# A small extra GpSimd instruction ahead of the normalise groups and the indirect-DMA groups, with its own SBUF tile and semaphore

A Trainium2 kernel in raw Bass, reviewed for correctness before it was run.

## The reference

~~~python
import numpy as np
import jax
import jax.numpy as jnp
def _softmax(x, axis=-1):
    return jax.nn.softmax(x, axis=axis)
def _gelu(x):
    return jax.nn.gelu(x, approximate=True)
def _silu(x):
    return jax.nn.silu(x)
def _sigmoid(x):
    return jax.nn.sigmoid(x)
def _layernorm(x, axis=-1, eps=1e-05):
    m = jnp.mean(x, axis=axis, keepdims=True)
    v = jnp.var(x, axis=axis, keepdims=True)
    return (x - m) / jnp.sqrt(v + eps)
def _scatter_add(tgt, idx, src, axis=0):
    return tgt.at[idx].add(src)
def _segment_sum(src, seg, n):
    return jax.ops.segment_sum(src, seg, n)
kernel_name = 'mk_vit_tower_d2_tok_img512_r4_03a5ab'
def setup_inputs(seed: int=0):
    np.random.seed(seed)
    _w = jnp.asarray
    def _rec_inputs():
        import jax
        import jax.numpy as jnp
        _rk = jax.random.key(seed)
        x = -0.000356955 + 1 * jax.random.normal(jax.random.fold_in(_rk, 1), (64, 3, 224, 224), jnp.float32)
        return x
    x = _rec_inputs()
    def _L0_tok_setup():
        import jax, jax.numpy as jnp
        import numpy as np
        P = 16
        SHIFT = P // 2
        EPS = 1e-05
        def _shift2d(img, dy, dx):
            H, W = (img.shape[2], img.shape[3])
            pad = ((0, 0), (0, 0), (max(dy, 0), max(-dy, 0)), (max(dx, 0), max(-dx, 0)))
            z = jnp.pad(img, pad)
            return z[:, :, max(-dy, 0):max(-dy, 0) + H, max(-dx, 0):max(-dx, 0) + W]
        def _patchify(img):
            B, C, H, W = img.shape
            nH, nW = (H // P, W // P)
            t = img.reshape(B, C, nH, P, nW, P).transpose(0, 2, 4, 1, 3, 5)
            return t.reshape(B, nH * nW, C * P * P)
        key = jax.random.key(seed)
        ks = jax.random.split(key, 8)
        B, C, H, Wd = (128, 3, 224, 224)
        embed_dim = 128
        d_main = embed_dim // 2
        d_shift = embed_dim // 8
        fan_in = C * P * P
        std = 0.02
        x = jax.random.normal(ks[0], (B, C, H, Wd), dtype=jnp.float32)
        W_main = jax.random.normal(ks[1], (d_main, fan_in), dtype=jnp.float32) * std
        b_main = jnp.zeros((d_main,), dtype=jnp.float32)
        W_sx = jax.random.normal(ks[2], (d_shift, fan_in), dtype=jnp.float32) * std
        b_sx = jnp.zeros((d_shift,), dtype=jnp.float32)
        W_sy = jax.random.normal(ks[3], (d_shift, fan_in), dtype=jnp.float32) * std
        b_sy = jnp.zeros((d_shift,), dtype=jnp.float32)
        ln_g = jnp.ones((embed_dim,), dtype=jnp.float32)
        ln_b = jnp.zeros((embed_dim,), dtype=jnp.float32)
        return {'x': x, 'W_main': W_main, 'b_main': b_main, 'W_sx': W_sx, 'b_sx': b_sx, 'W_sy': W_sy, 'b_sy': b_sy, 'ln_g': ln_g, 'ln_b': ln_b}
    _L0_tok_all = _L0_tok_setup()
    _L0_tok_in = {k: v for k, v in _L0_tok_all.items() if k in ('W_main', 'b_main', 'W_sx', 'b_sx', 'W_sy', 'b_sy', 'ln_g', 'ln_b')}
    del _L0_tok_all
    def _L0_attn_setup():
        import math
        import jax, jax.numpy as jnp
        import numpy as np
        INPUT_DIM = 128
        HIDDEN_DIM = 128
        BATCH = 8
        SEQ_LEN = 1024
        def _xavier(key, shape):
            fan_out, fan_in = shape
            limit = math.sqrt(6.0 / (fan_in + fan_out))
            return jax.random.uniform(key, shape, jnp.float32, -limit, limit)
        key = jax.random.key(seed)
        kx, kA, kB, kC, kD, kWg = jax.random.split(key, 6)
        return {'x': jax.random.normal(kx, (BATCH, SEQ_LEN, INPUT_DIM), jnp.float32), 'A': jax.random.uniform(kA, (HIDDEN_DIM,), jnp.float32, 0.8, 0.95), 'B': _xavier(kB, (HIDDEN_DIM, INPUT_DIM)), 'C': _xavier(kC, (HIDDEN_DIM, HIDDEN_DIM)), 'D': _xavier(kD, (HIDDEN_DIM, INPUT_DIM)), 'Wg': _xavier(kWg, (HIDDEN_DIM, INPUT_DIM)), 'bias_h': jnp.zeros((HIDDEN_DIM,), jnp.float32), 'bias_y': jnp.zeros((HIDDEN_DIM,), jnp.float32)}
    _L0_attn_all = _L0_attn_setup()
    _L0_attn_in = {k: v for k, v in _L0_attn_all.items() if k in ('A', 'B', 'C', 'D', 'Wg', 'bias_h', 'bias_y')}
    del _L0_attn_all
    def _L0_ffn_setup():
        import jax, jax.numpy as jnp
        import numpy as np
        MARK_AX = 0
        OP_MUL = 1
        OPCODE_BASE = 2
        ALU_LO, ALU_HI = (64, 80)
        AX_CARRY_LO, AX_CARRY_HI = (96, 112)
        OUTPUT_LO, OUTPUT_HI = (128, 144)
        NIB_A, NIB_B, RESULT, OP_START = (0, 1, 2, 3)
        GE_DIM = 160
        N_POS = 8
        N_LAYERS = 7
        OPCODE = 27
        def _decode_nibble(x16):
            return jnp.argmax(x16 > 0.5, axis=-1).astype(x16.dtype)
        key = jax.random.key(seed)
        k1, k2, k3 = jax.random.split(key, 3)
        x_bd = jax.random.uniform(k1, (4, 2048, 128), dtype=jnp.float32)
        W = jax.random.normal(k2, (N_LAYERS, GE_DIM, GE_DIM), dtype=jnp.float32) * 0.05
        b = jax.random.normal(k3, (N_LAYERS, GE_DIM), dtype=jnp.float32) * 0.01
        return {'x_bd': x_bd, 'W': W, 'b': b}
    _L0_ffn_all = _L0_ffn_setup()
    _L0_ffn_in = {k: v for k, v in _L0_ffn_all.items() if k in ('W', 'b')}
    del _L0_ffn_all
    def _L1_attn_setup():
        import jax, jax.numpy as jnp
        import numpy as np
        B, T, I, H, O = (32, 128, 128, 256, 128)
        key = jax.random.key(seed)
        ks = jax.random.split(key, 7)
        s_ih = 1.0 / np.sqrt(H)
        s_lin = 1.0 / np.sqrt(H)
        return {'x': jax.random.normal(ks[0], (B, T, I), dtype=jnp.float32), 'W_ih': jax.random.uniform(ks[1], (H, I), jnp.float32, -s_ih, s_ih), 'W_hh': jax.random.uniform(ks[2], (H, H), jnp.float32, -s_ih, s_ih), 'b_ih': jax.random.uniform(ks[3], (H,), jnp.float32, -s_ih, s_ih), 'b_hh': jax.random.uniform(ks[4], (H,), jnp.float32, -s_ih, s_ih), 'W_out': jax.random.uniform(ks[5], (O, H), jnp.float32, -s_lin, s_lin), 'b_out': jax.random.uniform(ks[6], (O,), jnp.float32, -s_lin, s_lin)}
    _L1_attn_all = _L1_attn_setup()
    _L1_attn_in = {k: v for k, v in _L1_attn_all.items() if k in ('W_ih', 'W_hh', 'b_ih', 'b_hh', 'W_out', 'b_out')}
    del _L1_attn_all
    def _L1_ffn_setup():
        import jax, jax.numpy as jnp
        import numpy as np
        B, N, D, E = (8, 2048, 128, 8)
        H = 2 * D
        key = jax.random.key(seed)
        ks = jax.random.split(key, 7)
        s = 0.02
        return {'x': jax.random.normal(ks[0], (B, N, D), dtype=jnp.float32), 'W1': jax.random.normal(ks[1], (E, D, H), dtype=jnp.float32) * s, 'b1': jnp.zeros((E, H), dtype=jnp.float32), 'W2': jax.random.normal(ks[2], (E, H, D), dtype=jnp.float32) * s, 'b2': jnp.zeros((E, D), dtype=jnp.float32), 'Wg': jax.random.normal(ks[3], (D, E), dtype=jnp.float32) * s, 'bg': jnp.zeros((E,), dtype=jnp.float32)}
    _L1_ffn_all = _L1_ffn_setup()
    _L1_ffn_in = {k: v for k, v in _L1_ffn_all.items() if k in ('W1', 'b1', 'W2', 'b2', 'Wg', 'bg')}
    del _L1_ffn_all
    return {'x': x, 'L0_tok_W_main': _L0_tok_in['W_main'], 'L0_tok_b_main': _L0_tok_in['b_main'], 'L0_tok_W_sx': _L0_tok_in['W_sx'], 'L0_tok_b_sx': _L0_tok_in['b_sx'], 'L0_tok_W_sy': _L0_tok_in['W_sy'], 'L0_tok_b_sy': _L0_tok_in['b_sy'], 'L0_tok_ln_g': _L0_tok_in['ln_g'], 'L0_tok_ln_b': _L0_tok_in['ln_b'], 'L0_attn_A': _L0_attn_in['A'], 'L0_attn_B': _L0_attn_in['B'], 'L0_attn_C': _L0_attn_in['C'], 'L0_attn_D': _L0_attn_in['D'], 'L0_attn_Wg': _L0_attn_in['Wg'], 'L0_attn_bias_h': _L0_attn_in['bias_h'], 'L0_attn_bias_y': _L0_attn_in['bias_y'], 'L0_ffn_W': _L0_ffn_in['W'], 'L0_ffn_b': _L0_ffn_in['b'], 'L1_attn_W_ih': _L1_attn_in['W_ih'], 'L1_attn_W_hh': _L1_attn_in['W_hh'], 'L1_attn_b_ih': _L1_attn_in['b_ih'], 'L1_attn_b_hh': _L1_attn_in['b_hh'], 'L1_attn_W_out': _L1_attn_in['W_out'], 'L1_attn_b_out': _L1_attn_in['b_out'], 'L1_ffn_W1': _L1_ffn_in['W1'], 'L1_ffn_b1': _L1_ffn_in['b1'], 'L1_ffn_W2': _L1_ffn_in['W2'], 'L1_ffn_b2': _L1_ffn_in['b2'], 'L1_ffn_Wg': _L1_ffn_in['Wg'], 'L1_ffn_bg': _L1_ffn_in['bg']}
def reference(x, L0_tok_W_main, L0_tok_b_main, L0_tok_W_sx, L0_tok_b_sx, L0_tok_W_sy, L0_tok_b_sy, L0_tok_ln_g, L0_tok_ln_b, L0_attn_A, L0_attn_B, L0_attn_C, L0_attn_D, L0_attn_Wg, L0_attn_bias_h, L0_attn_bias_y, L0_ffn_W, L0_ffn_b, L1_attn_W_ih, L1_attn_W_hh, L1_attn_b_ih, L1_attn_b_hh, L1_attn_W_out, L1_attn_b_out, L1_ffn_W1, L1_ffn_b1, L1_ffn_W2, L1_ffn_b2, L1_ffn_Wg, L1_ffn_bg):
    import jax
    import jax.numpy as jnp
    def _L0_tok_ref(x, W_main, b_main, W_sx, b_sx, W_sy, b_sy, ln_g, ln_b):
        import jax, jax.numpy as jnp
        import numpy as np
        P = 16
        SHIFT = P // 2
        EPS = 1e-05
        def _shift2d(img, dy, dx):
            H, W = (img.shape[2], img.shape[3])
            pad = ((0, 0), (0, 0), (max(dy, 0), max(-dy, 0)), (max(dx, 0), max(-dx, 0)))
            z = jnp.pad(img, pad)
            return z[:, :, max(-dy, 0):max(-dy, 0) + H, max(-dx, 0):max(-dx, 0) + W]
        def _patchify(img):
            B, C, H, W = img.shape
            nH, nW = (H // P, W // P)
            t = img.reshape(B, C, nH, P, nW, P).transpose(0, 2, 4, 1, 3, 5)
            return t.reshape(B, nH * nW, C * P * P)
        def proj(img, W, b):
            return jnp.einsum('bnf,of->bno', _patchify(img), W) + b
        main = proj(x, W_main, b_main)
        xl = proj(_shift2d(x, 0, -SHIFT), W_sx, b_sx)
        xr = proj(_shift2d(x, 0, SHIFT), W_sx, b_sx)
        yu = proj(_shift2d(x, -SHIFT, 0), W_sy, b_sy)
        yd = proj(_shift2d(x, SHIFT, 0), W_sy, b_sy)
        tok = jnp.concatenate([main, xl, xr, yu, yd], axis=-1)
        mu = jnp.mean(tok, axis=-1, keepdims=True)
        var = jnp.mean(jnp.square(tok - mu), axis=-1, keepdims=True)
        return (tok - mu) * jax.lax.rsqrt(var + EPS) * ln_g + ln_b
    def _L0_attn_ref(x, A, B, C, D, Wg, bias_h, bias_y):
        import math
        import jax, jax.numpy as jnp
        import numpy as np
        INPUT_DIM = 128
        HIDDEN_DIM = 128
        BATCH = 8
        SEQ_LEN = 1024
        def _xavier(key, shape):
            fan_out, fan_in = shape
            limit = math.sqrt(6.0 / (fan_in + fan_out))
            return jax.random.uniform(key, shape, jnp.float32, -limit, limit)
        hidden_dim = A.shape[0]
        g = jnp.clip(jax.nn.sigmoid(jnp.einsum('bti,hi->bth', x, Wg)), 0.05, 0.95)
        xB = jnp.einsum('bti,hi->bth', x, B)
        a_coef = 1.0 - g * (1.0 - A)
        b_coef = g * (xB + bias_h)
        def step(h, ab):
            a_t, b_t = ab
            h = a_t * h + b_t
            return (h, h)
        h0 = jnp.zeros((x.shape[0], hidden_dim), x.dtype)
        _, hs = jax.lax.scan(step, h0, (jnp.swapaxes(a_coef, 0, 1), jnp.swapaxes(b_coef, 0, 1)))
        hs = jnp.swapaxes(hs, 0, 1)
        scale = 1.0 / math.sqrt(hidden_dim)
        y = (jnp.einsum('bth,oh->bto', hs, C) + jnp.einsum('bti,hi->bth', x, D) + bias_y) * scale
        return y
    def _L0_ffn_ref(x_bd, W, b):
        import jax, jax.numpy as jnp
        import numpy as np
        MARK_AX = 0
        OP_MUL = 1
        OPCODE_BASE = 2
        ALU_LO, ALU_HI = (64, 80)
        AX_CARRY_LO, AX_CARRY_HI = (96, 112)
        OUTPUT_LO, OUTPUT_HI = (128, 144)
        NIB_A, NIB_B, RESULT, OP_START = (0, 1, 2, 3)
        GE_DIM = 160
        N_POS = 8
        N_LAYERS = 7
        OPCODE = 27
        def _decode_nibble(x16):
            return jnp.argmax(x16 > 0.5, axis=-1).astype(x16.dtype)
        B, S, D = x_bd.shape
        mask = (x_bd[..., MARK_AX] >= 0.5) & (x_bd[..., OP_MUL] >= 0.5)
        a_lo = _decode_nibble(x_bd[..., ALU_LO:ALU_LO + 16])
        a_hi = _decode_nibble(x_bd[..., ALU_HI:ALU_HI + 16])
        b_lo = _decode_nibble(x_bd[..., AX_CARRY_LO:AX_CARRY_LO + 16])
        b_hi = _decode_nibble(x_bd[..., AX_CARRY_HI:AX_CARRY_HI + 16])
        op_val = x_bd[..., OPCODE_BASE + OPCODE]
        x_ge = jnp.zeros((B, S, N_POS, GE_DIM), dtype=x_bd.dtype)
        x_ge = x_ge.at[..., 0, NIB_A].set(a_lo)
        x_ge = x_ge.at[..., 1, NIB_A].set(a_hi)
        x_ge = x_ge.at[..., 0, NIB_B].set(b_lo)
        x_ge = x_ge.at[..., 1, NIB_B].set(b_hi)
        x_ge = x_ge.at[..., :, OP_START + OPCODE].set(op_val[..., None])
        h = x_ge
        for i in range(N_LAYERS):
            h = jnp.einsum('bspd,ed->bspe', h, W[i]) + b[i]
            if i < N_LAYERS - 1:
                h = jax.nn.relu(h)
        res_lo = jnp.clip(jnp.round(h[..., 0, RESULT]), 0, 15).astype(jnp.int32)
        res_hi = jnp.clip(jnp.round(h[..., 1, RESULT]), 0, 15).astype(jnp.int32)
        m = mask[..., None].astype(x_bd.dtype)
        add_lo = 2.0 * jax.nn.one_hot(res_lo, 16, dtype=x_bd.dtype) * m
        add_hi = 2.0 * jax.nn.one_hot(res_hi, 16, dtype=x_bd.dtype) * m
        out = x_bd.at[..., OUTPUT_LO:OUTPUT_LO + 16].add(add_lo)
        out = out.at[..., OUTPUT_HI:OUTPUT_HI + 16].add(add_hi)
        return out
    def _L1_attn_ref(x, W_ih, W_hh, b_ih, b_hh, W_out, b_out):
        import jax, jax.numpy as jnp
        import numpy as np
        B, T, I, H, O = (32, 128, 128, 256, 128)
        xp = jnp.einsum('bti,hi->bth', x, W_ih) + b_ih + b_hh
        h0 = jnp.zeros((x.shape[0], W_hh.shape[0]), dtype=x.dtype)
        def step(h, xp_t):
            h = jax.nn.relu(xp_t + h @ W_hh.T)
            return (h, h)
        _, hs = jax.lax.scan(step, h0, jnp.swapaxes(xp, 0, 1))
        hs = jnp.swapaxes(hs, 0, 1)
        return jnp.einsum('bth,oh->bto', hs, W_out) + b_out
    def _L1_ffn_ref(x, W1, b1, W2, b2, Wg, bg):
        import jax, jax.numpy as jnp
        import numpy as np
        B, N, D, E = (8, 2048, 128, 8)
        H = 2 * D
        Bs, Ns, Ds = x.shape
        xf = x.reshape(Bs * Ns, Ds)
        logits = xf @ Wg + bg
        idx = jnp.argmax(logits, axis=-1)
        out = jnp.zeros_like(xf)
        num_experts = W1.shape[0]
        for e in range(num_experts):
            h = jax.nn.relu(xf @ W1[e] + b1[e])
            y = h @ W2[e] + b2[e]
            out = jnp.where((idx == e)[:, None], y, out)
        return out.reshape(Bs, Ns, Ds)
    h = _L0_tok_ref(x, L0_tok_W_main, L0_tok_b_main, L0_tok_W_sx, L0_tok_b_sx, L0_tok_W_sy, L0_tok_b_sy, L0_tok_ln_g, L0_tok_ln_b)
    h = h + _L0_attn_ref(_layernorm(h, axis=-1), L0_attn_A, L0_attn_B, L0_attn_C, L0_attn_D, L0_attn_Wg, L0_attn_bias_h, L0_attn_bias_y)
    h = h + _L0_ffn_ref(_layernorm(h, axis=-1), L0_ffn_W, L0_ffn_b)
    h = h + _L1_attn_ref(_layernorm(h, axis=-1), L1_attn_W_ih, L1_attn_W_hh, L1_attn_b_ih, L1_attn_b_hh, L1_attn_W_out, L1_attn_b_out)
    h = h + _L1_ffn_ref(_layernorm(h, axis=-1), L1_ffn_W1, L1_ffn_b1, L1_ffn_W2, L1_ffn_b2, L1_ffn_Wg, L1_ffn_bg)
    return h
_drawn_inputs = setup_inputs
def setup_inputs(seed=0):
    import zlib
    import numpy as np
    out = dict(_drawn_inputs(seed))
    spreads = {'L0_tok_b_main': (0.0, 0.1),
     'L0_tok_b_sx': (0.0, 0.1),
     'L0_tok_b_sy': (0.0, 0.1),
     'L0_tok_ln_g': (1.0, 0.2),
     'L0_tok_ln_b': (0.0, 0.1),
     'L0_attn_bias_h': (0.0, 0.1),
     'L0_attn_bias_y': (0.0, 0.752),
     'L1_ffn_b1': (0.0, 0.75),
     'L1_ffn_b2': (0.0, 0.1),
     'L1_ffn_bg': (0.0, 0.1)}
    factors = {'L1_attn_b_ih': 6.742, 'L1_attn_b_hh': 6.475, 'L1_attn_b_out': 2.823, 'L1_ffn_W1': 2.704}
    for name, (base, spread) in spreads.items():
        noise = np.random.default_rng([zlib.crc32(name.encode()), seed]).standard_normal(out[name].shape)
        drawn = base * np.exp(spread * noise) if base else spread * noise
        out[name] = jnp.asarray(drawn.astype(out[name].dtype))
    for name, factor in factors.items():
        out[name] = (out[name] * factor).astype(out[name].dtype)
    return out
~~~

## The kernel before

This version passed the check below.

Parts that the change does not touch are left out, as marked.

~~~python
from contextlib import ExitStack
import concourse.bass as bass
import numpy as np
from concourse import mybir
F32 = mybir.dt.float32
BF16 = mybir.dt.bfloat16
U32 = mybir.dt.uint32
I32 = mybir.dt.int32
ALU = mybir.AluOpType
ACT = mybir.ActivationFunctionType
AX = mybir.AxisListType
P = 128
B, SIDE, PATCH = 64, 14, 16
ROW = B * SIDE
HALF = ROW // 2
TILES = ROW // P
KC = 3 * PATCH * PATCH // P
PADDED = B * (SIDE + 1)
GROUP = 4
NE = 8
TOKENS = SIDE * ROW
TS = 256
MT = TS // P
CAP = TOKENS + TS
NTILES = (TOKENS + NE * (TS - 1)) // TS
WIDE = 2 * P + 4
WEXP = 4 * P + 4
NBUF = 4
NOWHERE = 60000.0
EPS = 1e-5
HSCALE = float(P) ** -0.5
SPANS = ((0, 4), (4, TILES))
V_TOKB, V_A, V_BH, V_BY, V_BO, NVEC = range(6)
LOOP = (2, 8)
LINKS = 43
PLAN = [
# ... lines 37 to 51 left out
JOBS = {"e": (2, 1), "gates": (4, 1), "o": (2, -1), "h4": (2, -1), "y": (2, 1), "h2": (2, 1),
        "d": (2, 2), "z5": (2, -1), "logits": (1, -1), "z3": (2, 1), "prefix": (1, -1),
        "project0": (1, 4), "project1": (1, 4)}
GENERAL = 4
# ... lines 56 to 77 left out
TURNS = bank_turns()
def build(nc, x, w_tok, w_attn, vectors, rows_gb, w_ih, w_hh, w_out, b_rnn, w_gate, b_gate,
          ident, first_ids, triangle, experts, places, out):
    with ExitStack() as ctx:
        def sb(name, shape, dt=F32):
            return ctx.enter_context(nc.sbuf_tensor(name, shape, dt))
        def psum(name):
            return ctx.enter_context(nc.psum_tensor(name, [P, 512], F32))
        def sem(name):
            return ctx.enter_context(nc.semaphore(name))
# ... lines 88 to 97 left out
        wih = sb("wih", [P, 2, P])
        whh = sb("whh", [P, 2, 2, P])
        whhp = [sb(f"whhp{i}", [P, 2, 2, P], BF16) for i in range(3)]
        wout = sb("wout", [P, 2, P])
        wgate = sb("wgate", [P, NE])
        bgate = sb("bgate", [P, NE])
        eye = sb("eye", [P, P])
        tri32 = sb("tri32", [P, P])
        tri = sb("tri", [P, P], BF16)
        ones = sb("ones", [P, P], BF16)
        region = sb("region", [P, NE])
        free = sb("free", [P, NE])
        ids = sb("ids", [P, TILES])
        rank = sb("rank", [P, NE])
        minus_half = sb("minus_half", [P, TILES])
        zeros = sb("zeros", [P, PADDED])
        xs = [sb(f"xs{i}", [P, KC, ROW]) for i in range(2)]
        yp = [sb(f"yp{i}", [P, 1 + PADDED]) for i in range(2)]
        sh = [sb(f"sh{i}", [P, PADDED]) for i in range(2)]
        tok = [sb(f"tok{i}", [P, ROW]) for i in range(2)]
        tokT = sb("tokT", [P, TILES, P])
        h1 = sb("h1", [P, TILES, P])
        z1 = sb("z1", [P, TILES, P])
        z1f = sb("z1f", [P, ROW])
        gate = sb("gate", [P, ROW])
        inp = sb("inp", [P, ROW])
        first_term = sb("first_term", [P, B])
        hs = [sb(f"hs{i}", [P, ROW]) for i in range(2)]
        ys = sb("ys", [P, ROW])
        h2 = sb("h2", [P, TILES, P])
        h3 = [sb(f"h3_{i}", [P, TILES, P]) for i in range(2)]
        z3 = sb("z3", [P, TILES, P])
        z3f = sb("z3f", [P, ROW])
        hr = [sb(f"hr{i}", [P, SIDE, 2, B]) for i in range(2)]
        hparts = [sb(f"hparts{i}", [P, 3, 2, B], BF16) for i in range(2)]
        rest = sb("rest", [P, 2, B])
        os_ = sb("os", [P, ROW])
        zh = [sb(f"zh{i}", [P, TILES, WIDE]) for i in range(2)]
        z5f = sb("z5f", [P, ROW])
        lg = sb("lg", [P, TILES, NE])
        lmax = sb("lmax", [P, TILES])
        onehot = sb("onehot", [P, TILES, NE])
        onehotb = sb("onehotb", [P, TILES * NE], BF16)
        place = sb("place", [P, TILES, NE])
        placef = sb("placef", [P, TILES])
        placeu = [sb(f"placeu{i}", [P, TILES], U32) for i in range(2)]
        pad = sb("pad", [P, MT, WIDE])
        tilex = sb("tilex", [1, NTILES, NE])
        tab = {n: t[0:1, 0:NTILES * NE].rearrange("p (t e) -> p t e", e=NE)
               for n, t in (("a", gate), ("b", inp))}
        row8 = {n: sb("row8_" + n, [1, NE]) for n in ("count", "tiles", "ends", "starts", "one")}
        row8i = sb("row8i", [1, NE], I32)
        tilef = {n: sb("tilef_" + n, [1, NTILES]) for n in ("place", "expert", "any")}
        tileu = {n: sb("tileu_" + n, [1, NTILES], U32) for n in ("place", "expert")}
        freeu = sb("freeu", [1, NE], U32)
        rows = [sb(f"rows{i}", [P, MT, WIDE]) for i in range(NBUF)]
        wexp = [sb(f"wexp{i}", [P, WEXP]) for i in range(NBUF)]
        fin = [xs[0][:, i, 0:TS].rearrange("p (m f) -> p m f", f=P) for i in range(NBUF)]
        hid = [xs[0][:, NBUF + i, 0:2 * TS].rearrange("p (m f) -> p m f", m=2) for i in range(2)]
        zt = [xs[1][:, i, 0:TS] for i in range(2)]
        yt = [xs[1][:, 2 + i, 0:TS] for i in range(2)]
        fid = [sb(f"fid{i}", [P, MT], U32) for i in range(NBUF)]
        stats = {k: sb("stats_" + k, [P, TILES, 6]) for k in ("tok", "h1", "h2", "h4")}
        mv = {k: sb("mv_" + k, [P, TILES, 2]) for k in ("tok", "h1", "h2", "h4")}
        rstd = {k: sb("rstd_" + k, [P, TILES]) for k in ("tok", "h1", "h2", "h4", "h3")}
        veps = {k: sb("veps_" + k, [P, TILES]) for k in ("tok", "h1", "h2", "h4", "h3")}
        k2 = sb("k2", [P, TILES])
        mr = sb("mr", [P, TILES])
        s3 = sb("s3", [P, TILES])
        scratch = sb("scratch", [P, 1])
        bank = [psum(f"bank{i}") for i in range(GENERAL)]
        pbank = [psum(f"pbank{i}") for i in range(2)]
        rbank = [psum(f"rbank{i}") for i in range(2)]
        weights_in = sem("weights_in")
        consts_done = sem("consts_done")
        x_in = [sem("x_in0"), sem("x_in1")]
        shifts_in = [sem("shifts_in0"), sem("shifts_in1")]
        did = {p: sem("did_" + p) for p in JOBS}
        left = {p: sem("left_" + p) for p in JOBS}
        tok_done = sem("tok_done")
        stepped = sem("stepped")
        state_done = sem("state_done")
        part_done = [sem(f"part_done{i}") for i in range(3)]
        split_done = sem("split_done")
        bparts_in = sem("bparts_in")
        xp_done = sem("xp_done")
        v = {n: sem("v_" + n) for n in ("ln1", "h2", "z3", "logits", "place")}
        pool_done = {n: sem("pool_" + n) for n in ("tok", "h1", "affine", "h2", "h3", "h4")}
        n_tok = sem("n_tok")
        z5_done = sem("z5_done")
        n1_done, h1_done = sem("n1_done"), sem("h1_done")
        scattered = [sem("scattered0"), sem("scattered1")]
        tables_done, pads_in = sem("tables_done"), sem("pads_in")
        tile_in = [sem(f"tile_in{i}") for i in range(NBUF)]
        t_z, t_zt, t_h, t_hid, t_hid1, t_y, t_yt, t_o, t_fin = (
            sem("t_" + n) for n in ("z", "zt", "h", "hid", "hid1", "y", "yt", "o", "fin"))
        out_done = [sem(f"out_done{i}") for i in range(NBUF)]
        sig_done = sem("sig_done")
        scan_done = sem("scan_done")
        h4_stats = sem("h4_stats")
        dve_chain = sem("dve_chain")
        t_ids = sem("t_ids")
        scratched = sem("scratched")
        def wv(i):
            return vec[:, i:i + 1]
        def slot(eng, s, piece, before_step):
            for j, group in enumerate(PLAN):
                if s.valid():
                    before_step(s, j)
                for name in group:
                    piece(s, name)
        def all_slots(eng, piece, step, before=lambda: None, steady=lambda: None):
            for n in range(-4, LOOP[0] + 1):
                slot(eng, Row(0, n), piece, step)
            before()
            with eng.Fori(LOOP[0], LOOP[1] - 1, 2) as base:
                for n in range(2):
                    slot(eng, Row(base, n + 1), piece, step)
                steady()
            for n in range(LOOP[1] + 1, SIDE + 1):
                slot(eng, Row(0, n), piece, step)
        block = ctx.enter_context(nc.Block())
        @block.sync
        def _(sp):
            sp.dma_start(wtok[:], w_tok).then_inc(weights_in, 16)
            for i in range(2):
                sp.dma_start(xs[i][:], x[i]).then_inc(x_in[i], 16)
            for dst, src in [(wattn, w_attn), (vec, vectors), (gb, rows_gb), (wih, w_ih),
                             (whh, w_hh), (wout, w_out), (brow, b_rnn), (wgate, w_gate),
                             (bgate, b_gate), (eye, ident), (ids, first_ids), (tri32, triangle)]:
                sp.dma_start(dst[:], src).then_inc(weights_in, 16)
            sp.wait_ge(split_done, 1)
            for i in range(3):
                sp.dma_start(bparts[i:i + 1, :], bsplit[0:1, i, :]).then_inc(bparts_in, 16)
            sp.wait_ge(consts_done, 1)
            def piece(s, name):
                if name == "xp1":
                    nxt = s.shift(5)
                    if nxt.valid() and not nxt.early():
                        sp.wait_ge(did["project1"], nxt.count(1, -1))
                        sp.dma_start(xs[nxt.par][:], x[nxt.index()]).then_inc(x_in[nxt.par], 16)
                if name == "finish_tok":
                    f, nxt = s.shift(3), s.shift(4)
                    if f.valid():
                        dst, mine = sh[f.par], yp[f.par]
                        if nxt.valid():
                            sp.wait_ge(left["project1"], nxt.count(1, 1))
                        if f.first():
                            sp.dma_start(dst[112:128, :], zeros[0:16, :]).then_inc(shifts_in[0], 16)
                        s_in = shifts_in[f.par]
                        sp.dma_start(dst[64:80, 0:PADDED - 1], mine[80:96, 2:]).then_inc(s_in, 16)
                        sp.dma_start(dst[80:96, :], mine[64:80, 0:PADDED]).then_inc(s_in, 16)
                        below = yp[nxt.par][112:128, 1:] if nxt.valid() else zeros[0:16, :]
                        sp.dma_start(dst[96:112, :], below).then_inc(s_in, 16)
                        if nxt.valid():
                            if not f.first():
                                sp.wait_ge(tok_done, f.count(1, 0))
                            sp.dma_start(sh[nxt.par][112:128, :], mine[96:112, 1:])\
                                .then_inc(shifts_in[nxt.par], 16)
            all_slots(sp, piece, lambda s, j: None)
            sp.wait_ge(tables_done, 1)
            for i in range(2):
                sp.wait_ge(scattered[i], 16 * TILES * SIDE // 2)
            for e in range(NE):
                at = sp.value_load(freeu[0:1, e:e + 1], min_val=0, max_val=NE * CAP - TS)
                sp.dma_start(places[bass.ds(at, TS), :].rearrange("(p m) f -> p m f", m=MT),
                             pad[:]).then_inc(pads_in, 16)
            sp.wait_ge(pads_in, 16 * NE)
            def load(t, i, first):
                if not first:
                    sp.wait_ge(t_fin, t - NBUF + 1)
                at = sp.value_load(tileu["place"][0:1, bass.ds(t, 1)], min_val=0,
                                   max_val=NE * CAP - TS)
                sp.dma_start(rows[i][:], places[bass.ds(at, TS), :].rearrange(
# ... lines 272 to 467 left out
        def _(act):
# ... lines 469 to 485 left out
                        act.wait_ge(tok_done, v_.count(1, -1))
                        act.wait_ge(shifts_in[(v_.par + 1) % 2], v_.shift(-1).pair_count(64) - 48)
                        act.wait_ge(did["d"], v_.count(2, -2))
                    nc.scalar.activation(tok[v_.par][0:64, c * HALF:(c + 1) * HALF],
                                         src[0:64, 0:HALF], ACT.Identity, bias=vec[0:64, 0:1])
                    dst = yp[v_.par][64:128, 1:].rearrange("p (b j) -> p b j", j=SIDE + 1)[
                        :, c * B // 2:(c + 1) * B // 2, 0:SIDE]
                    nc.scalar.activation(dst, src[64:128, 0:HALF].rearrange(
                        "p (b j) -> p b j", j=SIDE), ACT.Identity).then_inc(left[name], 1)
                if name == "d" and d.valid():
                    leave_transposes(d, "d", lambda a, b: tokT[:, a:b, :])
                if name == "e" and u.valid():
                    leave_transposes(u, "e", lambda a, b: z1f[:, a * P:b * P])
                if name == "gates" and u.valid():
                    for c in range(2):
                        act.wait_ge(did["gates"], u.count(4, 2 * c + 1))
                        nc.scalar.activation(gate[:, c * HALF:(c + 1) * HALF],
                                             turn_bank("gates", 2 * c)[:, 0:HALF],
                                             ACT.Sigmoid).then_inc(sig_done, 1)
                if name == "y" and u.valid():
                    for c in range(2):
                        leave(u, "y", c, ys[:, c * HALF:(c + 1) * HALF],
                              turn_bank("y", c)[:, 0:HALF], bias=byscaled[:, 0:1], scale=HSCALE)
                if name == "z3" and u.valid():
                    if not u.first():
                        act.wait_ge(xp_done, u.count(4, 0))
                    leave_transposes(u, "z3", lambda a, b: z3f[:, a * P:b * P])
                if name == "o" and w.valid():
                    for c in range(2):
                        leave(w, "o", c, os_[:, c * HALF:(c + 1) * HALF],
                              turn_bank("o", c)[:, 0:HALF], bias=wv(V_BO))
                if name == "z5" and w.valid():
                    leave_transposes(w, "z5", lambda a, b: z5f[:, a * P:b * P])
            all_slots(act, piece, lambda s, j: None)
            def tile_z(t, n, first):
                act.wait_ge(t_z, t + 1)
                if not first:
                    act.wait_ge(t_h, 2 * (t - 1))
                nc.scalar.activation(zt[n % 2][:], bank[n % 2][:, 0:TS], ACT.Identity)\
                    .then_inc(t_zt, 1)
            def tile_rest(t, i, first):
                act.wait_ge(t_h, 2 * t + 1)
                if not first:
                    act.wait_ge(t_y, t - 1)
                nc.scalar.activation(hid[i % 2][:, 0, :], pbank[0][:, 0:TS], ACT.Relu,
                                     bias=wexp[i][:, 4 * P:4 * P + 1]).then_inc(t_hid, 1)
                act.wait_ge(t_y, t + 1)
                if not first:
                    act.wait_ge(t_o, t - 1)
                nc.scalar.activation(yt[i % 2][:], bank[2 + i % 2][:, 0:TS], ACT.Identity,
                                     bias=wexp[i][:, 4 * P + 2:4 * P + 3]).then_inc(t_yt, 1)
            tile_z(0, 0, True)
            for t in range(NBUF):
                tile_z(t + 1, t + 1, t + 1 < 2)
                tile_rest(t, t, t < 2)
            with act.Fori(NBUF, NTILES - 2 * NBUF + 1, NBUF) as t:
                for i in range(NBUF):
                    tile_z(t + i + 1, i + 1, False)
                    tile_rest(t + i, i, False)
            for t in range(NTILES - NBUF, NTILES):
                if t + 1 < NTILES:
                    tile_z(t + 1, t + 1, False)
                tile_rest(t, t % NBUF, False)
        @block.gpsimd
        def _(pool):
            def inverse_root(key, r, per_row=1):
                nc.gpsimd.tensor_tensor(rstd[key][:], veps[key][:], minus_half[:], ALU.pow)\
                    .then_inc(pool_done[key], 1)
            pool.wait_ge(weights_in, 16 * 13)
            pool.wait_ge(consts_done, 1)
            def normalise(dst, src, key):
                for m in range(TILES):
                    ins = nc.gpsimd.tensor_scalar(
                        dst(m), src(m), mv[key][:, m, 0:1], rstd[key][:, m:m + 1],
                        ALU.subtract, ALU.mult)
                return ins
            def piece(s, name):
                u, w, d = s.shift(1), s.shift(-1), s.shift(2)
                if name == "ln1" and d.valid():
                    pool.wait_ge(n1_done, d.count(2, 1))
                    inverse_root("tok", d)
                    pool.wait_ge(pool_done["tok"], d.count(1, 1))
                    if not d.first():
                        pool.wait_ge(left["h2"], d.count(2, 0))
                    normalise(lambda m: h1[:, m, :], lambda m: tokT[:, m, :], "tok")\
                        .then_inc(n_tok, 1)
                    pool.wait_ge(n_tok, d.count(1, 1))
                    g = gb[:, 0, :].unsqueeze(1).broadcast_to([P, TILES, P])
                    b = gb[:, 1, :].unsqueeze(1).broadcast_to([P, TILES, P])
                    nc.gpsimd.tensor_tensor(h1[:], h1[:], g, ALU.mult)\
                        .then_inc(pool_done["affine"], 1)
                    pool.wait_ge(pool_done["affine"], d.count(2, 1))
                    nc.gpsimd.tensor_tensor(h1[:], h1[:], b, ALU.add)\
                        .then_inc(pool_done["affine"], 1)
                    pool.wait_ge(n1_done, d.count(2, 2))
                    inverse_root("h1", d)
                if name == "h2" and u.valid():
                    pool.wait_ge(h1_done, u.count(2, 1))
                    inverse_root("h2", u)
                    pool.wait_ge(h1_done, u.count(2, 2))
                    inverse_root("h3", u)
                if name == "h4" and w.valid():
                    pool.wait_ge(h4_stats, w.count(1, 1))
                    inverse_root("h4", w)
                    pool.wait_ge(pool_done["h4"], w.count(1, 1))
                    mine = zh[w.par]
                    normalise(lambda m: mine[:, m, 0:P], lambda m: mine[:, m, P:2 * P], "h4")\
                        .then_inc(z5_done, 1)
                if name == "prefix" and w.valid():
                    pool.wait_ge(v["place"], w.count(1, 1))
                    for m in range(TILES):
                        nc.gpsimd.indirect_dma_start(
                            places, bass.IndirectOffsetOnAxis(ap=placeu[w.par][:, m:m + 1], axis=0),
                            zh[w.par][:, m, :], None, bounds_check=NE * CAP - 1,
                            oob_is_err=False).then_inc(scattered[w.par], 16)
            all_slots(pool, piece, lambda s, j: None)
            def tile_out(t, i):
                pool.wait_ge(t_fin, t + 1)
                for m in range(MT):
                    nc.gpsimd.indirect_dma_start(
                        out, bass.IndirectOffsetOnAxis(ap=fid[i][:, m:m + 1], axis=0),
                        fin[i][:, m, :], None, bounds_check=TOKENS - 1,
                        oob_is_err=False).then_inc(out_done[i], 16)
            with pool.Fori(0, NTILES - NBUF + 1, NBUF) as t:
                for i in range(NBUF):
                    tile_out(t + i, i)
            for i in range(NBUF):
                pool.wait_ge(out_done[i], 16 * MT * NTILES // NBUF)
        @block.vector
        def _(dve):
            links = [0]
            def link(ins, s=Row(0, 0)):
                links[0] += 1
                ins.then_inc(dve_chain, 1)
                if isinstance(s.base, int):
                    dve.wait_ge(dve_chain, links[0])
                else:
                    dve.wait_ge(dve_chain, (s.base - LOOP[0]) * LINKS + links[0])
            link(dve.memset(zeros[:], 0.0))
            link(dve.memset(minus_half[:], -0.5))
            link(dve.memset(ones[:], 1.0))
            link(dve.memset(ones3[:], 1.0))
            link(dve.memset(row8["one"][:], 1.0))
            link(dve.memset(pad[:], 0.0))
            link(dve.memset(pad[:, :, 2 * P:2 * P + 1], NOWHERE))
            for i in range(2):
                link(dve.memset(yp[i][:], 0.0))
                link(dve.memset(zh[i][:, :, 2 * P:WIDE], 0.0))
            for e in range(NE):
                link(dve.memset(rank[:, e:e + 1], float(NE - e)))
                link(dve.memset(region[:, e:e + 1], float(e * CAP)))
            for t in range(NTILES):
                ins = dve.memset(tilex[:, t, :], float(t))
            link(ins)
            link(dve.tensor_copy(free[:], region[:]))
            dve.wait_ge(weights_in, 16 * 13)
            link(dve.tensor_tensor(brow[:, 0, :], brow[:, 0, :], brow[:, 1, :], ALU.add))
            for i in range(3):
                link(dve.tensor_copy(bsplit[:, i, :], brow[:, 0, :]))
                link(dve.tensor_tensor(brow[:, 0, :], brow[:, 0, :], bsplit[:, i, :],
                                       ALU.subtract))
                link(dve.tensor_copy(whhp[i][:], whh[:]))
                link(dve.tensor_tensor(whh[:], whh[:], whhp[i][:], ALU.subtract))
            dve.sem_inc(split_done, 1)
            link(dve.tensor_copy(tri[:], tri32[:]))
            link(dve.tensor_scalar(byscaled[:], wv(V_BY), HSCALE, None, ALU.mult))
            link(dve.tensor_scalar(a_minus_1[:], wv(V_A), -1.0, None, ALU.add))
            dve.sem_inc(consts_done, 1)
            def turn_bank(name, job):
                return bank[TURNS.index((name, job, JOBS[name][1])) % GENERAL]
            links_before = [0]
            def steady():
                turns = (LOOP[1] - LOOP[0]) // 2
                assert links[0] - links_before[0] == 2 * LINKS, links[0] - links_before[0]
                links[0] += (turns - 1) * 2 * LINKS
            def moments(s, key, src):
                for m in range(TILES):
                    ins = dve.bn_stats(stats[key][:, m, :], src[:, m, :])
                link(ins, s)
                dve.memset(scratch[:], 0.0).then_inc(scratched, 1)
                for m in range(TILES):
                    ins = dve.bn_aggr(mv[key][:, m, :], stats[key][:, m, :])
                link(ins, s)
                return dve.tensor_scalar(veps[key][:], mv[key][:, :, 1], EPS, None, ALU.add)
            def normalise(dst, src, key, scale):
                for m in range(TILES):
                    ins = dve.scalar_tensor_tensor(
                        dst[:, m, :], src[:, m, :], mv[key][:, m, 0:1],
                        scale[:, m:m + 1].broadcast_to([P, P]), ALU.subtract, ALU.mult)
                return ins
            def piece(s, name):
                u, w, f, d = s.shift(1), s.shift(-1), s.shift(3), s.shift(2)
                if name == "finish_tok" and f.valid():
                    dve.wait_ge(shifts_in[f.par], f.pair_count(64))
                    dve.wait_ge(left["project1"], f.count(1, 1))
                    if not f.early():
                        dve.wait_ge(did["d"], f.count(2, -2))
                    own = yp[f.par][64:128, 1:].rearrange("p (b j) -> p b j", j=SIDE + 1)
                    other = sh[f.par][64:128, :].rearrange("p (b j) -> p b j", j=SIDE + 1)
                    dve.scalar_tensor_tensor(
                        tok[f.par][64:128, :].rearrange("p (b j) -> p b j", j=SIDE),
                        own[:, :, 0:SIDE], vec[64:128, 0:1], other[:, :, 0:SIDE],
                        ALU.add, ALU.add).then_inc(tok_done, 1)
                if name == "ln1" and d.valid():
                    dve.wait_ge(left["d"], d.count(2, 2))
                    moments(s, "tok", tokT).then_inc(n1_done, 1)
                    dve.wait_ge(pool_done["affine"], d.count(2, 2))
                    moments(s, "h1", h1).then_inc(n1_done, 1)
                    dve.wait_ge(pool_done["h1"], d.count(1, 1))
                    if not d.first():
                        dve.wait_ge(did["e"], d.count(2, 0))
                    normalise(z1, h1, "h1", rstd["h1"]).then_inc(v["ln1"], 1)
                if name == "gates" and u.valid():
                    for c in range(2):
# ... lines 700 to 705 left out
                        dve.scalar_tensor_tensor(inp[:, cols], turn_bank("gates", 2 * c + 1)[:, 0:HALF],
                                                 wv(V_BH), gate[:, cols], ALU.add, ALU.mult)\
                            .then_inc(left["gates"], 1)
                    dve.wait_ge(left["gates"], u.count(4, 4))
                    link(dve.tensor_scalar(gate[:], gate[:], a_minus_1[:, 0:1], 1.0,
                                           ALU.mult, ALU.add), s)
                    a3 = gate[:].rearrange("p (b j) -> p b j", j=SIDE)
                    b3 = inp[:].rearrange("p (b j) -> p b j", j=SIDE)
                    if not u.first():
                        before = hs[1 - u.par][:].rearrange("p (b j) -> p b j", j=SIDE)
                        link(dve.tensor_tensor(first_term[:], a3[:, :, 0], before[:, :, SIDE - 1],
                                               ALU.mult), s)
                        link(dve.tensor_tensor(b3[:, :, 0], b3[:, :, 0], first_term[:], ALU.add), s)
                    link(dve.memset(a3[:, :, 0], 0.0), s)
                    if not u.early():
                        dve.wait_ge(did["y"], u.count(2, -2))
                    dve.tensor_tensor_scan(hs[u.par][:], gate[:], inp[:], 0.0, ALU.mult, ALU.add)\
                        .then_inc(scan_done, 1)
                    dve.wait_ge(scan_done, u.count(1, 1))
                if name == "h2" and u.valid():
                    for c, (a, b) in enumerate(SPANS):
                        dve.wait_ge(did["h2"], u.count(2, c + 1))
                        dve.tensor_tensor(h2[:, a:b, :], h1[:, a:b, :],
                                          turn_bank("h2", c)[:, 0:(b - a) * P].rearrange(
                                              "p (m f) -> p m f", f=P), ALU.add)\
                            .then_inc(left["h2"], 1)
                    dve.wait_ge(left["h2"], u.count(2, 2))
                    moments(s, "h2", h2).then_inc(h1_done, 1)
                    dve.wait_ge(pool_done["h2"], u.count(1, 1))
                    r2, m2, v2 = rstd["h2"], mv["h2"][:, :, 0], mv["h2"][:, :, 1]
                    link(dve.tensor_scalar(k2[:], r2[:], 1.0, None, ALU.add), s)
                    link(dve.tensor_tensor(mr[:], k2[:], k2[:], ALU.mult), s)
                    link(dve.tensor_tensor(mr[:], mr[:], v2, ALU.mult), s)
                    dve.tensor_scalar(veps["h3"][:], mr[:], EPS, None, ALU.add)\
                        .then_inc(h1_done, 1)
                    dve.wait_ge(pool_done["h3"], u.count(1, 1))
# ... lines 742 to 746 left out
                    link(normalise(dst, h2, "h2", r2), s)
                    dve.tensor_tensor(dst[:], dst[:], h2[:], ALU.add).then_inc(v["h2"], 1)
                    dve.wait_ge(v["h2"], u.count(1, 1))
                if name == "h4" and w.valid():
# ... lines 751 to 753 left out
                    for c, (a, b) in enumerate(SPANS):
                        dve.wait_ge(did["h4"], w.count(2, c + 1))
                        dve.tensor_tensor(mine[:, a:b, P:2 * P], h3[w.par][:, a:b, :],
                                          turn_bank("h4", c)[:, 0:(b - a) * P].rearrange(
                                              "p (m f) -> p m f", f=P), ALU.add)\
                            .then_inc(left["h4"], 1)
                    link(dve.tensor_copy(mine[:, :, 2 * P], ids[:]), s)
                    link(dve.tensor_scalar(ids[:], ids[:], float(ROW), None, ALU.add), s)
                    dve.wait_ge(left["h4"], w.count(2, 2))
                    moments(s, "h4", mine[:, :, P:2 * P]).then_inc(h4_stats, 1)
                if name == "logits" and w.valid():
# ... lines 765 to 767 left out
                    dve.tensor_tensor(lg[:], lg_in, bgate[:].unsqueeze(1).broadcast_to(
                        [P, TILES, NE]), ALU.add).then_inc(left["logits"], 1)
                    dve.wait_ge(left["logits"], w.count(1, 1))
                    link(dve.tensor_reduce(lmax[:], lg[:], AX.X, ALU.max), s)
# ... lines 772 to 783 left out
                if name == "prefix" and w.valid():
# ... lines 785 to 787 left out
                    link(dve.tensor_tensor(place[:], src[:, 0:wide].rearrange(
                        "p (m e) -> p m e", e=NE), free[:].unsqueeze(1).broadcast_to(
                            [P, TILES, NE]), ALU.add), s)
                    dve.tensor_tensor(free[:], free[:], src[:, wide:wide + NE], ALU.add)\
                        .then_inc(left["prefix"], 1)
                    link(dve.tensor_tensor(place[:], place[:], onehot[:], ALU.mult), s)
                    link(dve.tensor_reduce(placef[:], place[:], AX.X, ALU.add), s)
                    if not w.early():
                        dve.wait_ge(scattered[w.par], w.pair_count(16 * TILES) - 16 * TILES)
# ... lines 797 to 821 left out
            link(dve.tensor_tensor(count, free[0:1, :], region[0:1, :], ALU.subtract))
            link(dve.tensor_scalar(count, count, float(TS - 1), None, ALU.add))
            link(dve.tensor_copy(row8i[:], count))
            link(dve.tensor_single_scalar(row8i[:], row8i[:], TS.bit_length() - 1,
                                          ALU.logical_shift_right))
            link(dve.tensor_copy(tiles, row8i[:]))
            link(dve.tensor_tensor_scan(ends, one, tiles, 0.0, ALU.mult, ALU.add))
            link(dve.tensor_tensor(starts, ends, tiles, ALU.subtract))
            wide = [1, NTILES, NE]
# ... lines 831 to 835 left out
            link(dve.tensor_tensor(a[:], a[:], b[:], ALU.mult))
            link(dve.tensor_reduce(tilef["any"][:], a[:], AX.X, ALU.add))
            link(dve.tensor_tensor(b[:], tilex[:], over_tiles(starts), ALU.subtract))
            link(dve.scalar_tensor_tensor(b[:], b[:], float(TS), over_tiles(region[0:1, :]),
                                          ALU.mult, ALU.add))
            link(dve.tensor_tensor(b[:], b[:], a[:], ALU.mult))
            link(dve.tensor_reduce(tilef["place"][:], b[:], AX.X, ALU.add))
            link(dve.tensor_scalar(count, rank[0:1, :], -1.0, float(NE), ALU.mult, ALU.add))
            link(dve.tensor_tensor(b[:], a[:], over_tiles(count), ALU.mult))
            link(dve.tensor_reduce(tilef["expert"][:], b[:], AX.X, ALU.add))
            link(dve.tensor_scalar(tilef["any"][:], tilef["any"][:], -1.0, 1.0,
                                   ALU.mult, ALU.add))
            link(dve.scalar_tensor_tensor(tilef["place"][:], tilef["any"][:],
                                          free[0:1, NE - 1:NE], tilef["place"][:],
                                          ALU.mult, ALU.add))
            link(dve.tensor_copy(tileu["place"][:], tilef["place"][:]))
            link(dve.tensor_copy(tileu["expert"][:], tilef["expert"][:]))
            dve.tensor_copy(freeu[:], free[0:1, :]).then_inc(tables_done, 1)
            def tile_hidden(t, i, first):
# ... lines 855 to 857 left out
                dve.tensor_scalar(hid[i % 2][:, 1, :], pbank[1][:, 0:TS],
                                  wexp[i][:, 4 * P + 1:4 * P + 2], 0.0, ALU.add, ALU.max)\
                    .then_inc(t_hid1, 1)
            def tile_fin(t, i, first):
# ... lines 862 to 868 left out
                dve.tensor_tensor(fin[i][:], rows[i][:, :, P:2 * P],
                                  rbank[i % 2][:, 0:TS].rearrange("p (m f) -> p m f", f=P),
                                  ALU.add).then_inc(t_fin, 1)
            def first_use(t, i):
                return (t - i) * (16 * MT // NBUF)
# ... lines 874 to 900 left out
def kernel(**inputs):
# ... lines 902 to 933 left out
    args = [nc.dram_tensor(f"in_{k}", t.shape, mybir.dt.from_np(t.dtype),
                           kind="ExternalInput").ap() for k, t in arrays.items()]
    places = nc.dram_tensor("places", (NE * CAP, WIDE), F32, kind="Internal").ap()
    out = nc.dram_tensor("out", (TOKENS, P), F32, kind="ExternalOutput").ap()
# ... lines 938 to 943 left out
~~~

## The change

The GpSimd stream gets a tiny elementwise add, `carry()`, placed directly after the semaphore waits and before each group of `tensor_scalar` normalisations and each group of indirect scatters. That add is then the instruction that takes the wait, so the pointer-scalar operations and the indirect DMAs behind it start with nothing pending. It works on a private two-column tile, `carrier`, which VectorE zeroes in its preamble. It counts on its own semaphore, `carried`, much as VectorE's `scratch` memset counts on `scratched`.

~~~diff
--- before.py
+++ after.py
@@ -164,8 +164,9 @@
         k2 = sb("k2", [P, TILES])
         mr = sb("mr", [P, TILES])
         s3 = sb("s3", [P, TILES])
         scratch = sb("scratch", [P, 1])
+        carrier = sb("carrier", [P, 2])
         bank = [psum(f"bank{i}") for i in range(GENERAL)]
         pbank = [psum(f"pbank{i}") for i in range(2)]
         rbank = [psum(f"rbank{i}") for i in range(2)]
         weights_in = sem("weights_in")
@@ -197,8 +198,9 @@
         h4_stats = sem("h4_stats")
         dve_chain = sem("dve_chain")
         t_ids = sem("t_ids")
         scratched = sem("scratched")
+        carried = sem("carried")
         def wv(i):
             return vec[:, i:i + 1]
         def slot(eng, s, piece, before_step):
             for j, group in enumerate(PLAN):
@@ -552,9 +554,13 @@
                 nc.gpsimd.tensor_tensor(rstd[key][:], veps[key][:], minus_half[:], ALU.pow)\
                     .then_inc(pool_done[key], 1)
             pool.wait_ge(weights_in, 16 * 13)
             pool.wait_ge(consts_done, 1)
+            def carry():
+                nc.gpsimd.tensor_tensor(carrier[:, 0:1], carrier[:, 1:2], carrier[:, 1:2],
+                                        ALU.add).then_inc(carried, 1)
             def normalise(dst, src, key):
+                carry()
                 for m in range(TILES):
                     ins = nc.gpsimd.tensor_scalar(
                         dst(m), src(m), mv[key][:, m, 0:1], rstd[key][:, m:m + 1],
                         ALU.subtract, ALU.mult)
@@ -592,16 +598,18 @@
                     normalise(lambda m: mine[:, m, 0:P], lambda m: mine[:, m, P:2 * P], "h4")\
                         .then_inc(z5_done, 1)
                 if name == "prefix" and w.valid():
                     pool.wait_ge(v["place"], w.count(1, 1))
+                    carry()
                     for m in range(TILES):
                         nc.gpsimd.indirect_dma_start(
                             places, bass.IndirectOffsetOnAxis(ap=placeu[w.par][:, m:m + 1], axis=0),
                             zh[w.par][:, m, :], None, bounds_check=NE * CAP - 1,
                             oob_is_err=False).then_inc(scattered[w.par], 16)
             all_slots(pool, piece, lambda s, j: None)
             def tile_out(t, i):
                 pool.wait_ge(t_fin, t + 1)
+                carry()
                 for m in range(MT):
                     nc.gpsimd.indirect_dma_start(
                         out, bass.IndirectOffsetOnAxis(ap=fid[i][:, m:m + 1], axis=0),
                         fin[i][:, m, :], None, bounds_check=TOKENS - 1,
@@ -623,8 +631,9 @@
                     dve.wait_ge(dve_chain, (s.base - LOOP[0]) * LINKS + links[0])
             link(dve.memset(zeros[:], 0.0))
             link(dve.memset(minus_half[:], -0.5))
             link(dve.memset(ones[:], 1.0))
+            link(dve.memset(carrier[:], 0.0))
             link(dve.memset(ones3[:], 1.0))
             link(dve.memset(row8["one"][:], 1.0))
             link(dve.memset(pad[:], 0.0))
             link(dve.memset(pad[:, :, 2 * P:2 * P + 1], NOWHERE))
~~~

## The check

The check is the build for the chip, then a run in the instruction-level simulator with its race detector on. The run must end, and the outputs must be finite and agree with the reference within bounds. The ways it can end:

A. it passes
B. a data race: two accesses to the same memory (SBUF, PSUM or DRAM) that nothing orders, a PSUM bank conflict among them
C. a semaphore race: a wait that different increments can meet, or an increment or clear that is not ordered with a wait and can change what the wait sees
D. deadlock or hang: instructions wait on each other for ever, whether the build finds the cycle, the simulator stops, or the run times out
E. NaN or inf turns up in an output or on the way
F. wrong values: finite, but they differ from the reference by more than the check allows
G. a read of memory that was never written or still holds another tile's data, or an access out of bounds
H. the build refuses the kernel: no space, an operand or instruction that the hardware rules do not allow, or a check of the builder such as low-precision accumulation
I. the chip stops the program with an error

## The review, before the run

**Initialisation of `carrier`.** `carry()` reads column 1 twice and writes column 0. VectorE writes both columns once, with `link(dve.memset(carrier[:], 0.0))`. `link` waits on `dve_chain`, and `dve.sem_inc(consts_done, 1)` comes later in the same stream. GpSimd passes `pool.wait_ge(consts_done, 1)` before any row work. The read is initialised and ordered, and zero plus zero stays finite.

**The extra link.** The preamble gains one increment of `dve_chain`, and every later target comes from `links[0]`, which also gains one. Inside the loop the target is `(s.base - LOOP[0]) * LINKS + links[0]`, so the offset cancels. The `steady()` assertion compares a difference with `2 * LINKS`. The preamble runs before `all_slots`, and no link was added to a row piece, so 43 still holds.

**Semaphore `carried`.** No wait on it appears, so it can neither block nor be met by the wrong increment. It rises 14 × 3 = 42 times over the rows. It rises once per tile after that, and `NTILES` = (12544 + 2040) // 256 = 56. The end value of 98 is far below what `dve_chain` reaches. The kernel names roughly ninety semaphores, so one more fits in the 256 on the core, of which some are reserved.

**Existing orders.** No wait was moved or removed. In the row pieces each `carry()` sits between an existing wait and the work it protects. The scatter still follows `pool.wait_ge(v["place"], ...)`, and the output still follows `pool.wait_ge(t_fin, t + 1)`, in the same in-order stream. Counts on `n_tok`, `z5_done`, `scattered` and `out_done` are unchanged, because `normalise` still returns the last `tensor_scalar` and the indirect DMAs keep their increments.

**Write after write on `carrier[:, 0:1]`.** This place deserves the least trust.
- Before the "tok" carry, GpSimd waits for `pool_done["tok"]`, incremented by its own later `inverse_root`. Engine completion is in order, so an older carry is finished.
- Before the "h4" carry, the wait on `pool_done["h4"]` does the same.
- The "prefix" carry comes after `v["place"]`, which should depend on `z5_done` through the logits and, where an "ln1" piece comes between, on VectorE's own wait for `pool_done["affine"]`, although the middle of that chain is not shown.
- In `tile_out`, carry t and carry t+1 are separated only by two DMA issues and a wait on VectorE's `t_fin`. Nothing waits for carry t. The return path through `out_done[i]` can only reach the fourth tile later.

Only program order on GpSimd orders those 56 writes. The Trainium skill's GPSIMD reference says consecutive Pool instructions are no barrier between cores, but each core handles its own sixteen partitions in sequence. Both writes to a partition therefore come from the same core, in order, with the same value. No carry reads column 0, so the known read-after-write danger is absent; the two columns avoid it.

A detector that demands a semaphore for every same-engine overwrite would report this loop. The PSUM accumulation that this kernel already needs on TensorE suggests that in-order overwrites by one engine are accepted. That is an inference, because the visible code has no earlier unsynchronised overwrite on GpSimd.

**Legality.** The operands are fp32 `[128, 1]`, in SBUF, 4-byte aligned and starting at partition 0, with no PSUM operand. A GpSimd `tensor_tensor` already runs in `inverse_root`.

**Space.** The new tile takes 8 bytes per partition. Summing the visible tiles, with an estimate for the hidden weight tiles, gives about 200,000 bytes against about 208 KiB usable. A few bytes should fit.

**Deadlock.** `carry()` waits for nothing new, and its inputs are ready from the preamble onward. GpSimd's dependency graph gains no edge.

**Numerics.** No result reads `carrier`, so values match the previous passing version.

Chances: A 0.69, B 0.20, C 0.02, D 0.02, E 0.01, F 0.01, G 0.01, H 0.03, I 0.01.

Forecast: A.

## The result

The version failed with a data race.

~~~text
RaceCondition: Single-core race (core 0)
WRITE(carrier) without proper synchronization with prior op WRITE(carrier) which is Pool instruction #432, but this WRITE is only synchronized with Pool instructions through #431.
Prior Instruction I-7231 :  PL TensorTensor wait:S[v_place]>=14 out=[dt.float32@carrier_set:[[2, 128], [1, 1]]] in=[dt.float32@carrier_set+1:[[2, 128], [1, 1]], dt.float32@carrier_set+1:[[2, 128], [1, 1]]] op=AluOpType.add  update:S[carried]++1
Current Instruction I-7261 :  PL TensorTensor wait:S[t_fin]>=R[Pool_tmp_7258] out=[dt.float32@carrier_set:[[2, 128], [1, 1]]] in=[dt.float32@carrier_set+1:[[2, 128], [1, 1]], dt.float32@carrier_set+1:[[2, 128], [1, 1]]] op=AluOpType.add  update:S[carried]++1
~~~

## The repair

A later version passed the same check. Against the failing version:

~~~diff
--- before.py
+++ after.py
@@ -159,19 +159,19 @@
         fid = [sb(f"fid{i}", [P, MT], U32) for i in range(NBUF)]
         stats = {k: sb("stats_" + k, [P, TILES, 6]) for k in ("tok", "h1", "h2", "h4")}
         mv = {k: sb("mv_" + k, [P, TILES, 2]) for k in ("tok", "h1", "h2", "h4")}
         rstd = {k: sb("rstd_" + k, [P, TILES]) for k in ("tok", "h1", "h2", "h4", "h3")}
         veps = {k: sb("veps_" + k, [P, TILES]) for k in ("tok", "h1", "h2", "h4", "h3")}
         k2 = sb("k2", [P, TILES])
         mr = sb("mr", [P, TILES])
         s3 = sb("s3", [P, TILES])
         scratch = sb("scratch", [P, 1])
-        carrier = sb("carrier", [P, 2])
+        carrier = sb("carrier", [P, 3])
         bank = [psum(f"bank{i}") for i in range(GENERAL)]
         pbank = [psum(f"pbank{i}") for i in range(2)]
         rbank = [psum(f"rbank{i}") for i in range(2)]
         weights_in = sem("weights_in")
         consts_done = sem("consts_done")
         x_in = [sem("x_in0"), sem("x_in1")]
         shifts_in = [sem("shifts_in0"), sem("shifts_in1")]
         did = {p: sem("did_" + p) for p in JOBS}
         left = {p: sem("left_" + p) for p in JOBS}
@@ -192,18 +192,19 @@
         tile_in = [sem(f"tile_in{i}") for i in range(NBUF)]
         t_z, t_zt, t_h, t_hid, t_hid1, t_y, t_yt, t_o, t_fin = (
             sem("t_" + n) for n in ("z", "zt", "h", "hid", "hid1", "y", "yt", "o", "fin"))
         out_done = [sem(f"out_done{i}") for i in range(NBUF)]
         sig_done = sem("sig_done")
         scan_done = sem("scan_done")
         h4_stats = sem("h4_stats")
         dve_chain = sem("dve_chain")
         t_ids = sem("t_ids")
+        t_carried = sem("t_carried")
         scratched = sem("scratched")
         carried = sem("carried")
         def wv(i):
             return vec[:, i:i + 1]
         def slot(eng, s, piece, before_step):
             for j, group in enumerate(PLAN):
                 if s.valid():
                     before_step(s, j)
                 for name in group:
@@ -549,21 +550,21 @@
                     tile_z(t + 1, t + 1, False)
                 tile_rest(t, t % NBUF, False)
         @block.gpsimd
         def _(pool):
             def inverse_root(key, r, per_row=1):
                 nc.gpsimd.tensor_tensor(rstd[key][:], veps[key][:], minus_half[:], ALU.pow)\
                     .then_inc(pool_done[key], 1)
             pool.wait_ge(weights_in, 16 * 13)
             pool.wait_ge(consts_done, 1)
-            def carry():
-                nc.gpsimd.tensor_tensor(carrier[:, 0:1], carrier[:, 1:2], carrier[:, 1:2],
-                                        ALU.add).then_inc(carried, 1)
+            def carry(cell=0, count=carried):
+                nc.gpsimd.tensor_tensor(carrier[:, cell:cell + 1], carrier[:, 2:3],
+                                        carrier[:, 2:3], ALU.add).then_inc(count, 1)
             def normalise(dst, src, key):
                 carry()
                 for m in range(TILES):
                     ins = nc.gpsimd.tensor_scalar(
                         dst(m), src(m), mv[key][:, m, 0:1], rstd[key][:, m:m + 1],
                         ALU.subtract, ALU.mult)
                 return ins
             def piece(s, name):
                 u, w, d = s.shift(1), s.shift(-1), s.shift(2)
@@ -602,25 +603,29 @@
                     carry()
                     for m in range(TILES):
                         nc.gpsimd.indirect_dma_start(
                             places, bass.IndirectOffsetOnAxis(ap=placeu[w.par][:, m:m + 1], axis=0),
                             zh[w.par][:, m, :], None, bounds_check=NE * CAP - 1,
                             oob_is_err=False).then_inc(scattered[w.par], 16)
             all_slots(pool, piece, lambda s, j: None)
             def tile_out(t, i):
                 pool.wait_ge(t_fin, t + 1)
-                carry()
+                if not isinstance(t, int) or t:
+                    pool.wait_ge(t_carried, t)
+                carry(1, t_carried)
                 for m in range(MT):
                     nc.gpsimd.indirect_dma_start(
                         out, bass.IndirectOffsetOnAxis(ap=fid[i][:, m:m + 1], axis=0),
                         fin[i][:, m, :], None, bounds_check=TOKENS - 1,
                         oob_is_err=False).then_inc(out_done[i], 16)
-            with pool.Fori(0, NTILES - NBUF + 1, NBUF) as t:
+            for t in range(NBUF):
+                tile_out(t, t)
+            with pool.Fori(NBUF, NTILES - NBUF + 1, NBUF) as t:
                 for i in range(NBUF):
                     tile_out(t + i, i)
             for i in range(NBUF):
                 pool.wait_ge(out_done[i], 16 * MT * NTILES // NBUF)
         @block.vector
         def _(dve):
             links = [0]
             def link(ins, s=Row(0, 0)):
                 links[0] += 1
~~~

## Which parts matter

Each of these was run through the same check:

- the repair without its part at lines 617 to 617 (from `with pool.Fori(0, NTILES - NBUF + 1, NBUF) as t:`) of the failing version: passed the check
- only the part of the repair at lines 558 to 560 (from `def carry():`) of the failing version: was refused by the build ("IndexError: slice (Some(2), Some(3), None) for dimension 1 is out of range [0, 2] for [128, 2] /   line 210, in slot: piece(s, name) /   line 576, in piece: normalise(lambda m: h1[:, m, :], lambda m: tokT[:, m, :], "tok")")
- the repair without its part at lines 168 to 168 (from `carrier = sb("carrier", [P, 2])`) of the failing version: was refused by the build ("IndexError: slice (Some(2), Some(3), None) for dimension 1 is out of range [0, 2] for [128, 2] /   line 211, in slot: piece(s, name) /   line 577, in piece: normalise(lambda m: h1[:, m, :], lambda m: tokT[:, m, :], "tok")")
- only the part of the repair at lines 168 to 168 (from `carrier = sb("carrier", [P, 2])`) of the failing version: failed with a data race, as before
- only the part of the repair at lines 201 to 201 (from `scratched = sem("scratched")`) of the failing version: failed with a data race, as before
- only the part of the repair at lines 617 to 617 (from `with pool.Fori(0, NTILES - NBUF + 1, NBUF) as t:`) of the failing version: failed with a data race, as before

## Why

**The fault.** Every call of `carry()` writes the same cell, `carrier[:, 0:1]`, and counts on `carried`. No line waits on `carried`. A later carry is therefore ordered behind an earlier one only where some other wait happens to prove that the earlier one has finished.

**Inside the rows that proof exists.** The "tok" and "h4" carries stand behind a wait on `pool_done`, which an `inverse_root` later in the GpSimd stream than the previous carry increments. The prefix carry stands behind `v["place"]`, a count that should come after `z5_done` through the logits and, where an "ln1" piece comes between, after VectorE's own wait on `pool_done["affine"]`, though its increment is in lines left out. The run reached the tiles with no report from the rows, and the repair leaves the row carries without any new wait.

**At the step from rows to tiles the proof is missing.**
- The prior write waits for `S[v_place]>=14`, so it is the prefix carry of the last of the 14 rows, Pool instruction #432.
- In the last slot only `w` is still a valid row. The Pool work just before that carry is therefore the "h4" normalise of the same row, whose last `tensor_scalar` increments `z5_done`. That fits "only synchronized with Pool instructions through #431".
- After #432 GpSimd issues seven indirect DMAs and enters `tile_out`. The next carry in program order is the one for t = 0, i = 0 on the loop's first trip. It waits for `t_fin` alone.
- `t_fin` is incremented by VectorE. What it can know of GpSimd after #431 comes through `scattered`, which counts DMA completions and not the add. The message shows that the detector gives no credit for #432 from a DMA issued behind it, nor from the engine's program order.

So the second write to the same cell has nothing that the detector accepts as ordering it behind the first.

**The repair.** Three pieces act together.
- `carrier` grows to three columns, and the source moves to column 2.
- `carry(1, t_carried)` gives the tiles a cell of their own. The first tile carry then follows only the VectorE memset, which `consts_done` orders.
- `pool.wait_ge(t_carried, t)` holds carry t until the t tile carries before it have completed.

This is a cure in the detector's own terms. The cell shared by rows and tiles is gone, and the overwrites among the tiles carry a real wait with an exact count.

**What the part runs decide.** Peeling the first `NBUF` tiles out of the loop has nothing to do with the fault: the repair without it passed, and it alone failed as before. With t = 0 in the loop the new wait asks for at least 0, which holds at once. The wider tile alone, and the `t_carried` semaphore alone, each failed as before. The new `carry` needs the wider tile: both runs that had it without the wider tile ended in the `IndexError`.

**What stays open.** No run separates the new cell from the new wait. A second cell without the wait was not run, so it is not shown that carry t against carry t+1 would also be reported, though the same reasoning predicts it. Keeping one cell and waiting for `carried` to reach 42 + t before each tile carry was not run either.

## On a chip

Probably harmless on a chip: both writes put 0 + 0 into a column that no instruction reads, so their order cannot change a result. The Trainium skill's GPSIMD Engine Reference adds that each core serves its own sixteen partitions of every instruction, so both writes to a partition come from one core. No chip run is shown.

## The review in hindsight

The review named the right buffer and column as the least trusted place and gave the right letter 0.20, yet forecast A. It closed the suspicion with "The PSUM accumulation that this kernel already needs on TensorE suggests that in-order overwrites by one engine are accepted." That carries a rule over from matmuls into PSUM to GpSimd writes in SBUF without any check.

The visible code pointed the other way. VectorE puts a wait between `link(dve.memset(pad[:], 0.0))` and the overlapping memset of `pad` that follows. GpSimd waits on its own `pool_done["affine"]` before it rewrites `h1`. The review itself noted that it saw no unsynchronised overwrite on GpSimd, and that nothing waits on `carried`.

It also argued from what the silicon's cores do, while the check's detector asks for a semaphore.

It looked at carry t against carry t+1 and passed over the step from the last prefix carry to the first tile carry, the pair in the message. Asking what `t_fin` proves about the prefix carry would have found it.

## What to carry to other kernels

When an instruction is added only for its side effect on timing, its dummy output is still a write, and the detector can report a write to a shared cell that no wait orders behind the one before, even on one engine and with equal values, as it did here on GpSimd. For each such write, name the wait that proves the previous one complete, and look hardest where one phase of the kernel hands over to the next. A semaphore that is incremented and never waited on orders nothing, and here the completion of DMAs issued behind a compute instruction was not taken as proof that the instruction had finished.
